# A change to a kernel

A Trainium2 kernel in raw Bass for eight cores. Each change is traced through the code before it is run; then its result is given, and at the end why.

## The inputs

From the reference program:

~~~python
kernel_name = 'mk_adj_seq_d4_adj_128_a8b0b7'
~~~

The reference program's inputs, by name, type and shape, before any split over the cores:

~~~text
x: float32 [8, 2048, 128]
adj: int32 [2048, 2048]
L0_gnn_W: float32 [128, 128]
L0_gnn_a_src: float32 [128]
L0_gnn_a_dst: float32 [128]
L0_gnn_ln_gamma: float32 [128]
L0_gnn_ln_beta: float32 [128]
L1_gnn_Wq: float32 [128, 128]
L1_gnn_Wk: float32 [128, 128]
L1_gnn_Wv: float32 [128, 128]
L1_gnn_Wo: float32 [128, 128]
L1_gnn_bo: float32 [128]
L1_gnn_ln1_g: float32 [128]
L1_gnn_ln1_b: float32 [128]
L1_gnn_W1: float32 [128, 256]
L1_gnn_b1: float32 [256]
L1_gnn_W2: float32 [256, 128]
L1_gnn_b2: float32 [128]
L1_gnn_ln2_g: float32 [128]
L1_gnn_ln2_b: float32 [128]
L2_gnn_Wq: float32 [128, 128]
L2_gnn_Wk: float32 [128, 128]
L2_gnn_Wv: float32 [128, 128]
L2_gnn_Wo: float32 [128, 128]
L2_gnn_bo: float32 [128]
L2_gnn_ln1_g: float32 [128]
L2_gnn_ln1_b: float32 [128]
L2_gnn_W1: float32 [128, 256]
L2_gnn_b1: float32 [256]
L2_gnn_W2: float32 [256, 128]
L2_gnn_b2: float32 [128]
L2_gnn_ln2_g: float32 [128]
L2_gnn_ln2_b: float32 [128]
L3_gnn_W: float32 [128, 128]
L3_gnn_a_src: float32 [128]
L3_gnn_a_dst: float32 [128]
L3_gnn_ln_gamma: float32 [128]
L3_gnn_ln_beta: float32 [128]
~~~

## The kernel

This version passes the check below. Parts that the changes do not touch are left out, as marked.

~~~python
import numpy as np
import concourse.bass as bass
from concourse import mybir
from contextlib import ExitStack
F32 = mybir.dt.float32
I32 = mybir.dt.int32
BF16 = mybir.dt.bfloat16
ONE_HOT = mybir.dt.float8e4
ALU = mybir.AluOpType
ACT = mybir.ActivationFunctionType
AX = mybir.AxisListType
CORES = 8
P = 128
N, D = 2048, 128
RT = N // P
HEADS, HD = 8, 16
FFN = 2 * D
FC = FFN // P
C = 10
EDGES = C * P
NARROW, NARROW_C = 2, 8
CUTS = {10: (0, 4, 7, 10), 9: (0, 3, 6, 9), 8: (0, 3, 6, 8), 7: (0, 3, 5, 7), 6: (0, 2, 4, 6)}
WIDE = 4
FIRST_LOADS, LATER_LOADS = 2 * 3, 2 * 2 + 2 * 14
GS = 2
GROUPS = RT // GS
PER_TILE = len(CUTS[C]) - 1
PER_GROUP = GS * PER_TILE
CHUNKS = RT * PER_TILE
W2 = GS * D
G = GS * HEADS
IDLE_PRODUCTS = 8
RING = 6
BLK = 64
NBLK = N // BLK
COL_OFS, COL_LOC, TABW = NBLK, NBLK + 1, NBLK + 2
BIG = 2.0 ** 100
TINY = 1.0e-30
SLOPE = 0.2
EPS = 1e-5
SCALE = float(HD) ** -0.5
HW = D + 2
VW = D + HEADS
ARENA = 32000
KINDS = ("gat", "tf", "tf", "gat")
def width(t):
    return C if t < RT - NARROW else NARROW_C
def cols_of(t, k):
    return range(*CUTS[width(t)][k:k + 2])
def after(eng, sem, value):
    if value > 0:
        eng.wait_ge(sem, value)
class Semaphores:
    def __init__(self, nc):
        self.nc, self.made, self.phase = nc, {}, 0
    def get(self, name):
        if name not in self.made:
            self.made[name] = self.nc.alloc_semaphore(f"{name}_phase{self.phase}")
        return self.made[name]
    def renew(self):
        if self.made:
            self.nc.clear_and_free_semaphores(list(self.made.values()))
            self.nc.all_engine_barrier()
        self.made, self.phase = {}, self.phase + 1
class Steps:
    def __init__(self, eng, sem):
        self.eng, self.sem, self.n = eng, sem, 0
    def done(self, ins):
        ins.then_inc(self.sem, 1)
        self.n += 1
        return self.n
    def wait(self):
        after(self.eng, self.sem, self.n)
    def then(self, ins):
        self.done(ins)
        self.wait()
def build(nc, a, out, layers=4):
    ctx = ExitStack()
    with ctx:
        def sb(name, shape, dt=F32):
            return ctx.enter_context(nc.sbuf_tensor(name, shape, dt))
        sems = Semaphores(nc)
        sem = sems.get
        starts = nc.dram_tensor("starts", (GROUPS, G, EDGES + 2), BF16).ap()
        kv = {L: nc.dram_tensor(f"kv{L}", (N, 2 * D), F32).ap() for L, kind in enumerate(KINDS) if kind == "tf"}
        ident = sb("ident", [P, P])
        ident_low = sb("ident_low", [P, P], BF16)
        ones = sb("ones", [P, P])
        below = sb("below", [P, P])
        eps_col = sb("eps_col", [P, 1])
        fits = sb("fits", [P, 1], I32)
        x = sb("x", [P, RT, D])
        spread_bits = sb("spread_bits", [P, RT, EDGES], ONE_HOT)
        select_bits = sb("select_bits", [P, RT, C, P], ONE_HOT)
        neighbour = sb("neighbour", [P, RT, C], I32)
        q_parts = sb("q_parts", [P, RT, 3, D], BF16)
        w = {}
        for L, kind in enumerate(KINDS):
            if kind == "tf":
                w[L] = dict(qkv=sb(f"wqkv{L}", [P, 3 * D]), wo=sb(f"wo{L}", [P, D]), w1=sb(f"w1{L}", [P, FFN]),
                            w2=sb(f"w2{L}", [P, FC, D]), b1=sb(f"b1{L}", [P, FC]), rows=sb(f"rows{L}", [1, 2, D]),
                            gb=sb(f"gb{L}", [P, 4, D]))
            else:
                w[L] = dict(w=sb(f"w{L}", [P, HW]), av=sb(f"av{L}", [P, 2]), turned=sb(f"wt{L}", [P, D]),
                            dst=sb(f"dst{L}", [P, P]), gb=sb(f"gb{L}", [P, 2, D]))
        arena = sb("arena", [P, ARENA])
        def carve(*shapes):
            at, views = 0, []
            for shape in shapes:
                size = int(np.prod(shape))
                v = arena[:, at:at + size]
                names = "abcd"[:len(shape)]
                if len(shape) > 1:
                    v = v.rearrange(f"p ({' '.join(names)}) -> p {' '.join(names)}", **dict(zip(names[:-1], shape)))
                views.append(v)
                at += size
            assert at <= ARENA, (at, ARENA)
            return views
        pair = [ctx.enter_context(nc.psum_tensor(f"pair{i}", [P, 1024], F32)) for i in range(2)]
        bank = [pair[i // 2][:, i % 2 * 512:(i % 2 + 1) * 512] for i in range(4)] + [ctx.enter_context(nc.psum_tensor(f"bank{i}", [P, 512], F32))[:] for i in range(4, 8)]
        e = dict(nc=nc, a=a, out=out, sem=sem, kv=kv, ident=ident, ident_low=ident_low, ones=ones, below=below,
                 eps_col=eps_col, fits=fits, x=x, spread_bits=spread_bits, select_bits=select_bits,
                 starts=starts, neighbour=neighbour, q_parts=q_parts, w=w, carve=carve, pair=pair, bank=bank)
        graph_attention(e, 0, True, layers == 1)
        sems.renew()
        for L in (1, 2):
            if L < layers:
                transformer(e, L, layers == L + 1)
                sems.renew()
        if layers == 4:
            graph_attention(e, 3, False, True)
            sems.renew()
    return nc
class Projection:
    def __init__(self, e, L, kind, views, banks, sem):
        self.e, self.kind, self.L, self.banks = e, kind, L, banks
        self.deep = len(banks)
        self.w = e["w"].get(L)
        self.x_turned, self.rest, self.stage, self.h, self.sj = views
        new = lambda name: sem(f"project_{name}")
        self.turned, self.copied, self.product, self.high = new("turned"), new("copied"), new("product"), new("high")
        self.rested, self.middle, self.split, self.staged = new("rested"), new("middle"), new("split"), new("staged")
        self.stored = [new("stored0"), new("stored1")]
    def turn_pe(self, pe, g, x_ready, value):
        if self.kind == "out":
            return
        A = self.banks[g % self.deep][0]
        pe.wait_ge(x_ready, value)
        after(pe, self.staged, g - self.deep + 1)
        after(pe, self.rested, g - self.deep + 1 if self.kind == "tf" else 0)
        for b in range(GS):
            tr = pe.transpose(A[:, b * P:(b + 1) * P], self.e["x"][:, GS * g + b, :], self.e["ident"][:])
        tr.then_inc(self.turned, 1)
    def turn_act(self, act, g):
        if self.kind == "out":
            return
        act.wait_ge(self.turned, g + 1)
        after(act, self.product, g - self.deep + 1)
        act.copy(self.x_turned[g % self.deep], self.banks[g % self.deep][0][:, 0:W2]).then_inc(self.copied, 1)
    def multiply_pe(self, pe, g):
        if self.kind == "out":
            return
        A, Bk = self.banks[g % self.deep]
        x_turned = self.x_turned[g % self.deep]
        pe.wait_ge(self.copied, g + 1)
        if self.kind == "tf":
            for b in range(GS):
                lhs = x_turned[:, b * P:(b + 1) * P]
                pe.matmul(A[:, W2 + b * D:W2 + (b + 1) * D], lhs, self.w["qkv"][:, 0:D], start=True, stop=True)
                mm = pe.matmul(Bk[:, b * 2 * D:(b + 1) * 2 * D], lhs, self.w["qkv"][:, D:3 * D], start=True, stop=True)
        else:
            for b in range(GS):
                pe.matmul(Bk[:, b * HW:(b + 1) * HW], x_turned[:, b * P:(b + 1) * P], self.w["w"][:], start=True, stop=True)
            mm = pe.matmul(A[:, W2:2 * W2], self.w["dst"][:], x_turned, start=True, stop=True)
        mm.then_inc(self.product, 1)
    def evacuate_act(self, act, g):
        if self.kind == "out":
            return
        A, Bk = self.banks[g % self.deep]
        act.wait_ge(self.product, g + 1)
        if self.kind == "tf":
            q = self.e["q_parts"][:, GS * g:GS * g + GS, 0, :]
            act.copy(q, A[:, W2:2 * W2].rearrange("p (b d) -> p b d", b=GS)).then_inc(self.high, 1)
            after(act, self.stored[g % 2], 16 * GS * (g // 2))
            act.copy(self.stage[:, g % 2, :], Bk).then_inc(self.staged, 1)
        else:
            act.copy(self.h[:, GS * g:GS * g + GS, :], Bk[:, 0:GS * HW].rearrange("p (b n) -> p b n", b=GS))
            act.copy(self.sj[:, g * W2:(g + 1) * W2], A[:, W2:2 * W2]).then_inc(self.staged, 1)
    def rest_dve(self, v, g):
        if self.kind != "tf":
            return
        v.wait_ge(self.high, g + 1)
        after(v, self.split, g)
        parts = self.e["q_parts"][:, GS * g:GS * g + GS]
        v.tensor_tensor(self.rest.rearrange("p (b d) -> p b d", b=GS),
                        self.banks[g % self.deep][0][:, W2:2 * W2].rearrange("p (b d) -> p b d", b=GS), parts[:, :, 0, :],
                        ALU.subtract).then_inc(self.rested, 1)
    def middle_act(self, act, g):
        if self.kind != "tf":
            return
        act.wait_ge(self.rested, g + 1)
        act.copy(self.e["q_parts"][:, GS * g:GS * g + GS, 1, :], self.rest.rearrange("p (b d) -> p b d", b=GS)
                 ).then_inc(self.middle, 1)
    def low_dve(self, v, g):
        if self.kind != "tf":
            return
        v.wait_ge(self.middle, g + 1)
        parts = self.e["q_parts"][:, GS * g:GS * g + GS]
        v.tensor_tensor(parts[:, :, 2, :], self.rest.rearrange("p (b d) -> p b d", b=GS), parts[:, :, 1, :],
                        ALU.subtract).then_inc(self.split, 1)
    def store_sp(self, sp, g, x_ready, value):
        if self.kind == "tf":
            sp.wait_ge(self.staged, g + 1)
            for b in range(GS):
                t = GS * g + b
                sp.dma_start(self.e["kv"][self.L][t * P:(t + 1) * P, :], self.stage[:, g % 2, b * 2 * D:(b + 1) * 2 * D]
                             ).then_inc(self.stored[g % 2], 16)
        if self.kind == "out":
            sp.wait_ge(x_ready, value)
            rows = self.e["out"][GS * g * P:GS * (g + 1) * P, :].rearrange("(b p) d -> p b d", p=P)
            sp.dma_start(rows, self.e["x"][:, GS * g:GS * g + GS, :]).then_inc(self.stored[g % 2], 16)
    def all_stored(self, sp):
        if self.kind != "gat":
            for s in range(2):
                sp.wait_ge(self.stored[s], 16 * (GS if self.kind == "tf" else 1) * (GROUPS // 2))
class Norm:
    def __init__(self, e, sem, name, gb, gamma, y, views, rooms=1):
        self.e, self.gamma, self.beta, self.y, self.rooms = e, gb[:, gamma, :], gb[:, gamma + 1, :], y, rooms
        self.normal, self.stats, self.mv, self.sd, self.rs = views
        self.s = {k: sem(f"{name}_{k}") for k in ("added", "counted", "moments", "roots", "inverted", "centred", "out")}
    def moments_dve(self, v, g):
        for b in range(GS):
            ins = v.bn_stats(self.stats[:, b, :], self.y(g, b))
        ins.then_inc(self.s["counted"], 1)
        v.wait_ge(self.s["counted"], g + 1)
        for b in range(GS):
            ins = v.bn_aggr(self.mv[:, GS * (g % self.rooms) + b, :], self.stats[:, b, :])
        ins.then_inc(self.s["moments"], 1)
    def root_act(self, act, g):
        act.wait_ge(self.s["moments"], g + 1)
        act.activation(self.sd, self.mv[:, :, 1], ACT.Sqrt, bias=self.e["eps_col"][:, 0:1]).then_inc(self.s["roots"], 1)
# ... lines 242 to 256 left out
def graph_attention(e, L, first, last):
    nc, a, sem, carve, bank, pair = e["nc"], e["a"], e["sem"], e["carve"], e["bank"], e["pair"]
    ident, ones, x, w = e["ident"], e["ones"], e["x"], e["w"][L]
    follow = "out" if last else "tf"
    SCORES, TURNED, ROOMS = (3, 6, 2) if first else (5, 8, 2)
    TURN = bank[0:3] if first else bank[0:3] + bank[4:7]
    SUMS = bank[3:4] if first else [bank[3], bank[7]]
# ... lines 264 to 279 left out
    LOWERED = 1 + (GROUPS if first else 1)
# ... lines 281 to 283 left out
    def has(k, lag=0):
        return 0 <= k - lag < RT
    def has_group(g):
        return 0 <= g < GROUPS
    LAG = 1 if first else 2
    copied = sem("copied")
    def copy_quarter(act, q):
        act.wait_ge(p_turned, q + 1)
        after(act, gathered, q - TURNED + 1)
        act.copy(turned[:, q % TURNED, :], TURN[q % len(TURN)]).then_inc(copied, 1)
    def load_weights(eng, layers, loaded, parts=(0, 1)):
        def rows(src):
            return src.rearrange("(a n) -> a n", a=1)
        for Lk in layers:
            pre, wk = f"L{Lk}_gnn_", e["w"][Lk]
            if KINDS[Lk] == "gat":
                loads = [(wk["w"][:, 0:D], a[pre + "W"])]
                loads += [(wk["av"][:, k:k + 1], a[pre + m].rearrange("(p a) -> p a", a=1)) for k, m in enumerate(("a_src", "a_dst"))]
                gb = ("ln_gamma", "ln_beta")
            else:
                loads = [(wk["qkv"][:, k * D:(k + 1) * D], a[pre + m]) for k, m in enumerate(("Wq", "Wk", "Wv"))]
                loads += [(wk["wo"][:], a[pre + "Wo"]), (wk["w1"][:], a[pre + "W1"]),
# ... lines 306 to 309 left out
            norms = [(wk["gb"][:, k, :], rows(a[pre + m]).broadcast_to([P, D])) for k, m in enumerate(gb)]
            for dst, src in (loads if 0 in parts else []) + (norms if 1 in parts else []):
                eng.dma_start(dst, src).then_inc(loaded, 16)
    if first:
# ... lines 314 to 336 left out
        QUADS = PER_TILE
        select_turn = lambda t, k: QUADS * (t + max(t - 1, 0) // GS) + k
        start_turn = lambda g, k: QUADS * (min(GS * (g + 1) + 1, RT) + g) + k
    with nc.Block() as block:
        @block.sync
        def _(sp):
            def load(t):
                after(sp, bias_made, t - 1)
                sp.dma_start(adj_rows[:, t % 2, :], adj_tile(t)).then_inc(adj_in[t % 2], 16)
# ... lines 346 to 369 left out
        def _(g):
            if first:
                any_dt = dict(allow_small_or_imprecise_dtypes=True)
                g.memset(ones[:], 1.0)
                g.memset(e["eps_col"][:], EPS)
                g.memset(s["start_row"], 0.0).then_inc(const_made, 1)
                g.wait_ge(const_made, 1)
                g.affine_select(out=ident[:], in_=ones[:], compare_op=ALU.is_equal, fill=0.0, base=0,
                                pattern=[[-1, P]], channel_multiplier=1).then_inc(const_made, 1)
                g.affine_select(out=e["below"][:], in_=ones[:], compare_op=ALU.is_gt, fill=0.0, base=0,
                                pattern=[[1, P]], channel_multiplier=-1)
                g.affine_select(out=s["keep64"].rearrange("p (t b) -> p t b", b=BLK),
                                in_=ones[:, 0:1].broadcast_to([P, C * BLK]).rearrange("p (t b) -> p t b", b=BLK),
                                compare_op=ALU.is_gt, fill=0.0, base=0, pattern=[[0, C], [1, BLK]], channel_multiplier=0)
                g.memset(s["ones_blk"], 1.0)
                g.iota(s["iota2"], pattern=[[2, EDGES]], base=1, channel_multiplier=0, **any_dt)
                g.iota(s["edge_id"], pattern=[[P, C]], base=0, channel_multiplier=1, **any_dt)
                g.iota(tab[:, :, COL_LOC:COL_LOC + 1], pattern=[[0, RT], [0, 1]], base=1, channel_multiplier=1, **any_dt)
                g.wait_ge(const_made, 2)
                g.tensor_copy(e["ident_low"][:], ident[:]).then_inc(const_made, 1)
            def gather_blocks(t):
                g.wait_ge(gidx_made, t + 1)
                after(g, blk_read, t - 2)
                for c in range(width(t)):
                    g.indirect_dma_start(out=s["ablk"][:, t % 3, c, :], out_offset=None, in_=adj_blocks,
                                         in_offset=bass.IndirectOffsetOnAxis(ap=s["gidx"][:, t % 4, c:c + 1], axis=0)
                                         ).then_inc(blk_in[t % 3], 16)
# ... lines 397 to 400 left out
        def _(pe):
            if first:
# ... lines 403 to 409 left out
                for k, Lk in enumerate((0, 3)):
                    mm = pe.matmul(bank[1][:, 2 * k:2 * k + 2], e["w"][Lk]["turned"][:], e["w"][Lk]["av"][:], start=True, stop=True)
                mm.then_inc(wa_made, 1)
                own_turn(1)
# ... lines 414 to 420 left out
            def prefix_sums(t):
                pe.wait_ge(counted, t + 1)
                after(pe, table_made, t)
                after(pe, tab_read, t - 2)
                pe.matmul(bank[5][:, 352:353], e["below"][:], tab[:, t, NBLK - 1:NBLK], start=True, stop=True)
                pe.matmul(bank[5][:, 353:354], ones[:], tab[:, t, NBLK - 1:NBLK], start=True, stop=True).then_inc(prefix, 1)
            def look_up(t):
                pe.wait_ge(onehot_made, t + 1)
                after(pe, tab_read, t)
                pe.wait_ge(table_made, min(t + 3, RT))
                for c in range(width(t)):
                    lhs = spread_bits[:, t, c * P:(c + 1) * P]
                    pe.matmul(bank[5][:, c * TABW:(c + 1) * TABW], lhs, s["hi"][:, t, :], start=True, stop=False)
                    mm = pe.matmul(bank[5][:, c * TABW:(c + 1) * TABW], lhs, s["lo"][:, t, :], start=False, stop=True)
                mm.then_inc(tab_ready, 1)
                for k in range(QUADS):
                    after(pe, turn_read, select_turn(t, k))
                    for c in cols_of(t, k):
                        at = (c - cols_of(t, k)[0]) * P
                        mm = pe.matmul(bank[4][:, at:at + P], spread_bits[:, t, c * P:(c + 1) * P],
                                       e["ident_low"][:], start=True, stop=True)
                    mm.then_inc(turn_full, 1)
            def turn_starts(g):
                pe.wait_ge(flags_made, GS * g + GS)
                for k in range(QUADS):
                    pe.wait_ge(turn_read, start_turn(g, k))
                    for c in cols_of(GS * g, k):
                        at = (c - cols_of(GS * g, k)[0]) * P
                        tr = pe.transpose(bank[4][0:G, at:at + P],
                                          s["flags"][:, g % 2, c].rearrange("p t h -> p (t h)"), ident[:])
                    tr.then_inc(turn_full, 1)
            def turn_probs(t, quarters):
                pe.wait_ge(raised, t + 1)
                for part in quarters:
                    q = 4 * t + part
                    after(pe, copied, q - len(TURN) + 1)
                    for j in range(4):
                        at = (4 * part + j) * P
                        tr = pe.transpose(TURN[q % len(TURN)][:, j * P:(j + 1) * P], score[:, t % SCORES, at:at + P], ident[:])
                    tr.then_inc(p_turned, 1)
            def gather_values(t, quarters):
                after(pe, norm.s["added"], t - len(SUMS) + 1)
                for part in quarters:
                    q = 4 * t + part
                    pe.wait_ge(copied, q + 1)
                    for j in range(4):
                        jt = 4 * part + j
                        mm = pe.matmul(SUMS[t % len(SUMS)][:, 0:D], turned[:, q % TURNED, j * P:(j + 1) * P], h[:, jt, 0:D],
                                       start=(jt == 0), stop=(jt == RT - 1))
                    mm.then_inc(gathered, 1)
# ... lines 471 to 490 left out
        def _(act):
# ... lines 492 to 507 left out
            def far(t):
                act.wait_ge(table_made, t + 1)
                after(act, onehot_made, t)
                edges = width(t) * P
                act.activation(s["far"][:, 0:edges], s["iota2"][:, 0:edges], ACT.Abs, bias=s["minus_sum"][:, t:t + 1]).then_inc(far_made, 1)
            def keep_rows(t):
                act.wait_ge(tab_ready, t + 1)
                after(act, based, t)
                act.copy(s["got"][:, 0:width(t)], bank[5][:, 0:width(t) * TABW].rearrange("p (c n) -> p c n", n=TABW)).then_inc(tab_read, 1)
            def keep_select(t):
                for k in range(QUADS):
                    act.wait_ge(turn_full, select_turn(t, k) + 1)
                    cols = cols_of(t, k)
                    act.copy(select_bits[:, t, cols[0]:cols[-1] + 1, :].rearrange("p c i -> p (c i)"), bank[4][:, 0:len(cols) * P],
                             saturate=False).then_inc(turn_read, 1)
            def keep_starts(g):
                for k in range(QUADS):
                    act.wait_ge(turn_full, start_turn(g, k) + 1)
                    cols = cols_of(GS * g, k)
                    if k == 0:
                        act.wait_ge(const_made, 1)
                        after(act, starts_out[g % 2], 16 * (g // 2))
                    act.activation(s["start_row"][0:G, g % 2, cols[0] * P:(cols[-1] + 1) * P], bank[4][0:G, 0:len(cols) * P], ACT.Copy, scale=-BIG
                                   ).then_inc(turn_read, 1)
            def raise_scores(t):
                act.wait_ge(shifted, t + 1)
                act.activation(score[:, t % SCORES, :], score[:, t % SCORES, :], ACT.Exp, bias=shift[:, t:t + 1],
                               accum_out=den[:, t:t + 1]).then_inc(raised, 1)
            def copy_probs(t):
                for q in range(4 * t, 4 * t + 4):
                    copy_quarter(act, q)
# ... lines 539 to 559 left out
        def _(v):
            ch = Steps(v, chain)
            tally, by_block, by_column = Steps(v, tallied), Steps(v, block_steps), Steps(v, column_steps)
            def make_bias(t):
                v.wait_ge(adj_in[t % 2], 16 * (t // 2 + 1))
                v.tensor_scalar(bias, adj_rows[:, t % 2, :], 0, -BIG, ALU.is_equal, ALU.mult).then_inc(bias_made, 1)
            def lower():
                v.tensor_scalar(si_down, h[:, :, D], SLOPE - 1.0, None, ALU.mult).then_inc(lowered, 1)
            def lower_row():
                parts = GROUPS if first else 1
                for i in range(parts):
                    if first:
                        v.wait_ge(own.staged, i + 1)
                    cols = slice(i * N // parts, (i + 1) * N // parts)
                    v.tensor_scalar(sj_low[:, cols], sj[:, cols], SLOPE, None, ALU.mult).then_inc(lowered, 1)
                lower()
            def slope(t):
                if t == 0:
                    v.wait_ge(lowered, LOWERED)
                after(v, p_turned, 4 * (t - SCORES) + 4)
                v.scalar_tensor_tensor(score[:, t % SCORES, :], sj_low, si_down[:, t:t + 1], sj, ALU.add, ALU.max).then_inc(sloped, 1)
# ... lines 581 to 602 left out
            def running_sums(t):
                if t == 0:
                    v.wait_ge(const_made, 3)
                tally.wait()
                v.tensor_tensor_scan(tab[:, t, 0:NBLK], s["ones_blk"], s["cnt"], 0.0, ALU.mult, ALU.add).then_inc(counted, 1)
            def make_table(t):
                v.wait_ge(prefix, t + 1)
                v.wait_ge(counted, t + 1)
                ch.then(v.tensor_copy(tab[:, t, COL_OFS:COL_OFS + 1], bank[5][:, 352:353]))
                v.tensor_copy(s["total"][:, t:t + 1], bank[5][:, 353:354])
                v.scalar_tensor_tensor(s["minus_sum"][:, t:t + 1], bank[5][:, 352:353], -2.0, tab[:, t, NBLK - 1:NBLK],
                                       ALU.mult, ALU.subtract)
                ch.then(v.tensor_copy(s["hi"][:, t, :], tab[:, t, :]))
                v.tensor_tensor(s["lo"][:, t, :], tab[:, t, :], s["hi"][:, t, :], ALU.subtract).then_inc(table_made, 1)
            def one_hot(t):
                v.wait_ge(far_made, t + 1)
                edges = width(t) * P
                v.tensor_scalar(spread_bits[:, t, 0:edges], s["far"][:, 0:edges], tab[:, t, NBLK - 1:NBLK], None, ALU.is_lt,
                                saturate=False).then_inc(onehot_made, 1)
            def find(t, u):
                for_block, for_column = has(t), has(u)
# ... lines 624 to 657 left out
                if for_block:
                    by_block.wait()
                    v.tensor_reduce(base, part, AX.X, ALU.max).then_inc(based, 1)
                    by_block.done(v.tensor_scalar(blk, blk, float(NBLK - 1), None, ALU.min))
                    after(v, turn_full, start_turn(g - 2, QUADS) if g >= 2 else 0)
                    v.tensor_tensor(s["flags"][:, g % 2, 0:c, b, :], over(starts, HEADS), over(unused, HEADS), ALU.max).then_inc(flags_made, 1)
                if for_column:
# ... lines 665 to 678 left out
                    v.tensor_scalar(neighbour[:, u, 0:cu], col, float(N - 1), None, ALU.min).then_inc(found, 1)
            def add_residual(t):
                v.wait_ge(raised, t + 1)
                ch.then(v.tensor_scalar(inv_den[:, t:t + 1], den[:, t:t + 1], TINY, None, ALU.max))
                ch.then(v.reciprocal(inv_den[:, t:t + 1], inv_den[:, t:t + 1]))
                v.wait_ge(gathered, 4 * t + 4)
                v.scalar_tensor_tensor(x[:, t, :], SUMS[t % len(SUMS)][:, 0:D], inv_den[:, t:t + 1], x[:, t, :], ALU.mult, ALU.add
                                       ).then_inc(norm.s["added"], 1)
            for k in range(RT + 14):
                if has(k, LAG + 2):
                    add_residual(k - LAG - 2)
                if (k - LAG - 3) % 2 == 0 and has_group((k - LAG - 3) // 2):
                    v.wait_ge(norm.s["added"], GS * ((k - LAG - 3) // 2) + GS)
                    norm.moments_dve(v, (k - LAG - 3) // 2)
                if k == 0:
                    lower_row()
                    slope(0)
                if has(k):
                    make_bias(k)
                    top_score(k)
                if first:
                    find(k - 4, k - 7)
                if first and has(k, 1):
                    make_table(k - 1)
                if first and has(k):
                    running_sums(k)
                pairs, late = divmod(k - LAG - 6, 4)
                if late < 2 and has_group(2 * pairs + late):
                    g = 2 * pairs + late
                    norm.apply_dve(v, g, x[:, GS * g:GS * g + GS, :])
                if first and has(k, 2):
                    one_hot(k - 2)
                if k % 2 == 1 and has_group((k - 11) // 2):
                    project.rest_dve(v, (k - 11) // 2)
                if k % 2 == 0 and has_group((k - 12) // 2):
                    project.low_dve(v, (k - 12) // 2)
            if first:
                for tiles in (slice(0, RT - NARROW), slice(RT - NARROW, RT)):
                    ch.then(v.tensor_scalar(s["over"][:, tiles], s["total"][:, tiles], float(width(tiles.start) * P), None, ALU.subtract))
                ch.then(v.tensor_reduce(s["row_over"], s["over"], AX.X, ALU.max))
                ch.then(v.tensor_scalar(e["fits"][:], s["row_over"], 0.0, None, ALU.is_le))
def transformer(e, L, last):
    nc, a, sem, carve, bank, pair = e["nc"], e["a"], e["sem"], e["carve"], e["bank"], e["pair"]
    ident, ones, x, w = e["ident"], e["ones"], e["x"], e["w"][L]
    q_parts, kv = e["q_parts"], e["kv"][L]
    follow = "out" if last else KINDS[L + 1]
    (h, sj, kv_ring, weighted, prod, score, turned, row_max, start_row, prob, select, o, den, o_turned, y1, normal, x1,
     x1_turned, hidden, y2, stats, mv, sd, rs, x_turned) = carve(
        (RT, HW), (N,), (RING, C, 2 * D), (4, WIDE, VW), (2, WIDE, D), (2, C, GS, HEADS), (EDGES,), (EDGES,),
        (2, EDGES // 2 + 1), (2, C, G), (2, WIDE, P), (2, GS, D), (GS, HEADS), (W2,), (W2,), (W2,), (W2,), (W2,), (FC, W2),
        (W2,), (GS, 6), (GS, 2), (GS,), (GS,), (W2,))
    stage, rest = carve((2, 4 * D), (W2,))
    start_row = start_row.bitcast(BF16)
    project_views = ([x_turned], rest, stage, h, sj)
    project = Projection(e, L + 1, follow, project_views, [(bank[2], bank[3])], sem)
    project_dense = Projection(e, L + 1, follow, project_views, [(bank[6], bank[7])], sem)
    tile_of = lambda y: lambda g, b: y[:, b * D:(b + 1) * D]
    norm1 = Norm(e, sem, "norm1", w["gb"], 0, tile_of(y1), (normal, stats, mv, sd, rs))
    norm2 = Norm(e, sem, "norm2", w["gb"], 2, tile_of(y2), (normal, stats, mv, sd, rs))
    A, Bk = bank[6], bank[7]
    SUMS = bank[5]
    kv_in = [[sem(f"kv_in{r}_{k}") for k in range(PER_TILE)] for r in range(RING)]
    start_in = [sem("start_in0"), sem("start_in1")]
    spread, prod_made, score_made, tp_full, tp_read = sem("spread"), sem("prod_made"), sem("score_made"), sem("tp_full"), sem("tp_read")
    scans, maxima_full, shifted, raised, den_put, widened, weighed, summed = (sem("scans"), sem("maxima_full"), sem("shifted"), sem("raised"), sem("den_put"),
                                                                sem("widened"), sem("weighed"), sem("summed"))
    den_steps, o_ready = sem("den_steps"), sem("o_ready")
    o_tr, o_copied, y1_prod, x1_tr, x1_copied, h_prod, h_relu, y2_prod = (
        sem(n) for n in ("o_tr", "o_copied", "y1_prod", "x1_tr", "x1_copied", "h_prod", "h_relu", "y2_prod"))
    TURNS = PER_TILE
    TURN = (bank[4], bank[2], bank[3])
    MAXIMA = bank[4][:, 0:C * G]
    def chunk_cols(t, k):
        cuts = CUTS[width(t)]
        return slice(cuts[k], cuts[k + 1])
    def edges_in(t, k):
        return 16 * sum(chunk_cols(u, k).stop - chunk_cols(u, k).start for u in range(t % RING, t + 1, RING))
    def chunk(n):
        t, k = divmod(n, PER_TILE)
        return t, t // GS, t % GS, chunk_cols(t, k)
    def chunks_of(g, part, parts):
        size = PER_GROUP // parts
        return range(PER_GROUP * g + size * part, PER_GROUP * g + size * part + size)
    class Tail:
        @staticmethod
        def turn_o_pe(pe, g):
            pe.wait_ge(o_ready, GS * g + GS)
            after(pe, norm2.s["added"], g)
            for b in range(GS):
                tr = pe.transpose(A[:, b * P:(b + 1) * P], o[:, g % 2, b, :], ident[:])
            tr.then_inc(o_tr, 1)
        @staticmethod
        def project_o_pe(pe, g):
            pe.wait_ge(o_copied, g + 1)
            for b in range(GS):
                pe.matmul(Bk[:, b * D:(b + 1) * D], o_turned[:, b * P:(b + 1) * P], w["wo"][:], start=True, stop=False)
                mm = pe.matmul(Bk[:, b * D:(b + 1) * D], ones[0:1, :], w["rows"][0:1, 0, :], start=False, stop=True)
            mm.then_inc(y1_prod, 1)
        @staticmethod
        def turn_x1_pe(pe, g):
            pe.wait_ge(norm1.s["out"], g + 1)
            for b in range(GS):
                tr = pe.transpose(A[:, b * P:(b + 1) * P], x1[:, b * D:(b + 1) * D], ident[:])
            tr.then_inc(x1_tr, 1)
        @staticmethod
        def hidden_pe(pe, g):
            pe.wait_ge(x1_copied, g + 1)
            for c in range(FC):
                mm = pe.matmul(Bk[:, c * W2:(c + 1) * W2], w["w1"][:, c * P:(c + 1) * P], x1_turned, start=True, stop=True)
            mm.then_inc(h_prod, 1)
        @staticmethod
        def feed_back_pe(pe, g):
            pe.wait_ge(h_relu, FC * g + FC)
            for b in range(GS):
                at = A[:, W2 + b * D:W2 + (b + 1) * D]
                for c in range(FC):
                    pe.matmul(at, hidden[:, c, b * P:(b + 1) * P], w["w2"][:, c, :], start=(c == 0), stop=False)
                mm = pe.matmul(at, ones[0:1, :], w["rows"][0:1, 1, :], start=False, stop=True)
            mm.then_inc(y2_prod, 1)
        @staticmethod
        def copy_o_act(act, g):
            act.wait_ge(o_tr, g + 1)
            after(act, y1_prod, g)
            act.copy(o_turned, A[:, 0:W2]).then_inc(o_copied, 1)
        @staticmethod
        def copy_x1_act(act, g):
            act.wait_ge(x1_tr, g + 1)
            after(act, h_prod, g)
            act.copy(x1_turned, A[:, 0:W2]).then_inc(x1_copied, 1)
        @staticmethod
        def hidden_act(act, g):
            after(act, y2_prod, g)
            for c in range(FC):
                act.wait_ge(h_prod, g + 1)
                act.activation(hidden[:, c, :], Bk[:, c * W2:(c + 1) * W2], ACT.Relu, bias=w["b1"][:, c:c + 1]).then_inc(h_relu, 1)
        @staticmethod
        def first_sum_dve(v, g):
            v.wait_ge(y1_prod, g + 1)
            v.tensor_tensor(y1.rearrange("p (b d) -> p b d", b=GS), Bk[:, 0:W2].rearrange("p (b d) -> p b d", b=GS),
                            x[:, GS * g:GS * g + GS, :], ALU.add).then_inc(norm1.s["added"], 1)
            v.wait_ge(norm1.s["added"], g + 1)
            norm1.moments_dve(v, g)
        @staticmethod
        def first_norm_dve(v, g):
            norm1.apply_dve(v, g, x1.rearrange("p (b d) -> p b d", b=GS))
        @staticmethod
        def second_sum_dve(v, g):
            v.wait_ge(y2_prod, g + 1)
            v.wait_ge(norm1.s["out"], g + 1)
            v.tensor_tensor(y2, A[:, W2:2 * W2], x1, ALU.add).then_inc(norm2.s["added"], 1)
            v.wait_ge(norm2.s["added"], g + 1)
            norm2.moments_dve(v, g)
        @staticmethod
        def second_norm_dve(v, g):
            norm2.apply_dve(v, g, x[:, GS * g:GS * g + GS, :])
    STEPS = PER_GROUP * (GROUPS - 1) + 27
    def due(n, lag):
        g, late = divmod(n - lag, PER_GROUP)
        return [g] if late == 0 and 0 <= g < GROUPS else []
    def edges_gpsimd(pool):
        for t in range(RT):
            r = t % RING
            after(pool, weighed, PER_TILE * (t - RING + 1))
            for k in range(PER_TILE):
                for c in range(C)[chunk_cols(t, k)]:
                    pool.indirect_dma_start(out=kv_ring[:, r, c, :], out_offset=None, in_=kv,
                                            in_offset=bass.IndirectOffsetOnAxis(ap=e["neighbour"][:, t, c:c + 1], axis=0)
                                            ).then_inc(kv_in[r][k], 16)
    def edges_sync(sp):
        for n in range(STEPS):
            for g in due(n, 0):
                after(sp, scans, 2 * (g - 2) + 2)
                sp.dma_start(start_row[0:G, g % 2, :], e["starts"][g]).then_inc(start_in[g % 2], 16)
            for g in due(n, 20):
                project.store_sp(sp, g, norm2.s["out"], g + 1)
        project.all_stored(sp)
    def edges_tensor(pe):
        def spread_queries(n):
            t, _, _, cols = chunk(n)
            after(pe, prod_made, n - 1)
            for i, c in enumerate(range(C)[cols]):
                for part in range(3):
                    mm = pe.matmul(bank[n % 2][:, i * D:(i + 1) * D], e["spread_bits"][:, t, c * P:(c + 1) * P],
                                   q_parts[:, t, part, :], start=(part == 0), stop=(part == 2))
            mm.then_inc(spread, 1)
        def turn_scores(g):
            pe.wait_ge(score_made, PER_GROUP * (g + 1))
            after(pe, shifted, g)
            after(pe, tp_read, TURNS * g)
            after(pe, project.staged, g - 2 if follow != "out" else 0)
            after(pe, project.rested, g - 2 if follow == "tf" else 0)
            for k in range(TURNS):
                for c in cols_of(GS * g, k):
                    at = (c - cols_of(GS * g, k)[0]) * P
                    tr = pe.transpose(TURN[k][0:G, at:at + P],
                                      score[:, g % 2, c].rearrange("p t h -> p (t h)"), ident[:])
                tr.then_inc(tp_full, 1)
        def turn_maxima(g):
            pe.wait_ge(scans, 2 * g + 2)
            for c in range(width(GS * g)):
                tr = pe.transpose(MAXIMA[:, c * G:(c + 1) * G], row_max[0:G, c * P:(c + 1) * P], ident[0:G, 0:G])
            tr.then_inc(maxima_full, 1)
        def sum_values(n):
            t, g, b, cols = chunk(n)
            pe.wait_ge(weighed, n + 1)
            pe.wait_ge(den_put, n + 1)
            pe.wait_ge(widened, n + 1)
            after(pe, o_ready, GS * g)
            at = SUMS[:, b * VW:(b + 1) * VW]
            for i, c in enumerate(range(C)[cols]):
                mm = pe.matmul(at, select[:, n % 2, i, :], weighted[:, n % 4, i, :], start=(c == 0), stop=(c == width(t) - 1))
            mm.then_inc(summed, 1)
        def keep_warm(n):
            if n >= CHUNKS:
                pe.wait_ge(prod_made, CHUNKS)
                for _ in range(IDLE_PRODUCTS):
                    pe.matmul(bank[0][:, 0:P], e["ident_low"][:], e["ident_low"][:], start=True, stop=True)
        def sum_part(g, part):
            for n in chunks_of(g, part, 3):
                sum_values(n)
        for n in range(STEPS):
            if n < CHUNKS:
                spread_queries(n)
            for g in due(n, 12):
                keep_warm(n)
                Tail.turn_o_pe(pe, g)
            for g in due(n, 7):
                keep_warm(n)
                turn_maxima(g)
            for g in due(n, 9):
                keep_warm(n)
                sum_part(g, 0)
            for g in due(n, 12):
                keep_warm(n)
                Tail.project_o_pe(pe, g)
            for g in due(n, 16):
                keep_warm(n)
                Tail.hidden_pe(pe, g)
            for g in due(n, 19):
                keep_warm(n)
                project.multiply_pe(pe, g)
            for g in due(n, 10):
                sum_part(g, 1)
            for g in due(n, 11):
                sum_part(g, 2)
            for g in due(n, 15):
                keep_warm(n)
                Tail.turn_x1_pe(pe, g)
            for g in due(n, 16):
                keep_warm(n)
                Tail.feed_back_pe(pe, g)
            for g in due(n, 5):
                keep_warm(n)
                turn_scores(g)
            for g in due(n, 18):
                keep_warm(n)
                pe.wait_ge(tp_read, TURNS * min(g + 3, GROUPS))
                project.turn_pe(pe, g, norm2.s["out"], g + 1)
    def edges_scalar(act):
        def copy_scores(g):
            after(act, scans, 2 * g)
            for k in range(TURNS):
                act.wait_ge(tp_full, TURNS * g + k + 1)
                cols = cols_of(GS * g, k)
                act.copy(turned[0:G, cols[0] * P:(cols[-1] + 1) * P], TURN[k][0:G, 0:len(cols) * P]).then_inc(tp_read, 1)
        def raise_scores(g):
            act.wait_ge(shifted, g + 1)
            at = prob[:, g % 2, 0:width(GS * g)].rearrange("p c g -> p (c g)")
            act.activation(at, at, ACT.Exp, scale=SCALE).then_inc(raised, 1)
            act.wait_ge(raised, g + 1)
        def prepare_sum(n):
            t, g, b, cols = chunk(n)
            many = cols.stop - cols.start
            after(act, summed, n - 1)
            act.copy(select[:, n % 2, 0:many], e["select_bits"][:, t, cols, :]).then_inc(widened, 1)
            act.copy(weighted[:, n % 4, 0:many, D:VW], prob[:, g % 2, cols, b * HEADS:(b + 1) * HEADS]).then_inc(den_put, 1)
        def prepare_part(g, part):
            for n in chunks_of(g, part, 3):
                prepare_sum(n)
        for n in range(STEPS):
            for g in due(n, 6):
                copy_scores(g)
            for g in due(n, 8):
                prepare_part(g, 0)
            for g in due(n, 26):
                project.middle_act(act, g)
            for g in due(n, 14):
                Tail.copy_x1_act(act, g)
            for g in due(n, 7):
                raise_scores(g)
            for g in due(n, 11):
                prepare_part(g, 2)
            for g in due(n, 12):
                Tail.copy_o_act(act, g)
            for g in due(n, 18):
                project.turn_act(act, g)
            for g in due(n, 8):
                prepare_part(g, 1)
            for g in due(n, 13):
                norm1.root_act(act, g)
            for g in due(n, 17):
                norm2.root_act(act, g)
            for g in due(n, 22):
                project.evacuate_act(act, g)
            for g in due(n, 14):
                Tail.hidden_act(act, g)
    def edges_vector(v):
        def score_edges(n):
            t, g, b, cols = chunk(n)
            many = cols.stop - cols.start
            r = t % RING
            v.wait_ge(kv_in[r][n % PER_TILE], edges_in(t, n % PER_TILE))
            v.wait_ge(spread, n + 1)
            after(v, score_made, n - 1)
            v.tensor_tensor(prod[:, n % 2, 0:many], bank[n % 2][:, 0:many * D].rearrange("p (c d) -> p c d", c=many),
                            kv_ring[:, r, cols, 0:D], ALU.mult).then_inc(prod_made, 1)
            v.wait_ge(prod_made, n + 1)
            if n % PER_GROUP == 0:
                after(v, shifted, g - 1)
            v.tensor_reduce(score[:, g % 2, cols, b, :], prod[:, n % 2, 0:many].rearrange("p c (h w) -> p c h w", w=HD), AX.X,
                            ALU.add).then_inc(score_made, 1)
        def sweep(g):
            v.wait_ge(tp_read, TURNS * (g + 1))
            v.wait_ge(start_in[g % 2], 16 * (g // 2 + 1))
            after(v, maxima_full, g)
            edges = width(GS * g) * P
            v.tensor_tensor_scan(row_max[0:G, 0:edges], start_row[0:G, g % 2, 0:edges], turned[0:G, 0:edges], -BIG, ALU.add, ALU.max
                                 ).then_inc(scans, 1)
            v.wait_ge(scans, 2 * g + 1)
            back = row_max[0:G, 0:edges][:, ::-1]
            v.tensor_tensor_scan(back, start_row[0:G, g % 2, 1:edges + 1][:, ::-1], back, -BIG, ALU.add, ALU.max).then_inc(scans, 1)
        def shift(g):
            v.wait_ge(maxima_full, g + 1)
            after(v, den_put, PER_GROUP * (g - 1))
            c = width(GS * g)
            v.tensor_tensor(prob[:, g % 2, 0:c].rearrange("p c g -> p (c g)"), score[:, g % 2, 0:c].rearrange("p c t h -> p (c t h)"),
                            MAXIMA[:, 0:c * G], ALU.subtract).then_inc(shifted, 1)
        def weigh(n):
            t, g, b, cols = chunk(n)
            many = cols.stop - cols.start
            v.wait_ge(raised, g + 1)
            after(v, summed, n - 3)
            v.tensor_tensor(weighted[:, n % 4, 0:many, 0:D].rearrange("p c (h w) -> p c h w", w=HD),
                            kv_ring[:, t % RING, cols, D:2 * D].rearrange("p c (h w) -> p c h w", w=HD),
                            prob[:, g % 2, cols, b * HEADS:(b + 1) * HEADS].rearrange("p c (h a) -> p c h a", a=1
                                                                                       ).broadcast_to([P, many, HEADS, HD]),
                            ALU.mult).then_inc(weighed, 1)
        def divide(g):
            at = SUMS[:, 0:GS * VW].rearrange("p (b n) -> p b n", b=GS)
            v.wait_ge(summed, PER_GROUP * (g + 1))
            v.tensor_scalar(den, at[:, :, D:VW], TINY, None, ALU.max).then_inc(den_steps, 1)
            v.wait_ge(den_steps, 2 * g + 1)
            v.reciprocal(den, den).then_inc(den_steps, 1)
            v.wait_ge(den_steps, 2 * g + 2)
            for b in range(GS):
                v.tensor_tensor(o[:, g % 2, b, :].rearrange("p (h w) -> p h w", w=HD),
                                at[:, b, 0:D].rearrange("p (h w) -> p h w", w=HD),
                                den[:, b, :].rearrange("p (h a) -> p h a", a=1).broadcast_to([P, HEADS, HD]), ALU.mult
                                ).then_inc(o_ready, 1)
        def weigh_part(g, part):
            for n in chunks_of(g, part, 3):
                weigh(n)
        for n in range(STEPS):
            if n < CHUNKS:
                score_edges(n)
            for g in due(n, 9):
                weigh_part(g, 2)
            for g in due(n, 16):
                Tail.second_sum_dve(v, g)
            for g in due(n, 7):
                weigh_part(g, 0)
            for g in due(n, 6):
                shift(g)
            for g in due(n, 11):
                divide(g)
            for g in due(n, 21):
                project.rest_dve(v, g)
            for g in due(n, 13):
                Tail.first_norm_dve(v, g)
            for g in due(n, 17):
                Tail.second_norm_dve(v, g)
            for g in due(n, 5):
                sweep(g)
            for g in due(n, 12):
                Tail.first_sum_dve(v, g)
            for g in due(n, 8):
                weigh_part(g, 1)
            for g in due(n, 26):
                project.low_dve(v, g)
    (_, _, keys_values, k_turned, adj_rows, bias, masked, weights_turned, q_tile, q_heads, head_mask, top, top_shift,
     total) = carve((RT, HW), (N,), (RT, 2 * D), (N,), (N,), (N // 2,), (N,), (N,), (D,), (HEADS, P), (HEADS,), (1,), (1,), (1,))
    adj_rows, bias = adj_rows.bitcast(I32), bias.bitcast(BF16)
    mask_made, table_in, rows_in = sem("d_mask_made"), sem("d_table_in"), sem("d_rows_in")
    k_tr, k_copied, q_steps, q_tr, q_masked, bias_made = (sem(n) for n in ("d_k_tr", "d_k_copied", "d_q_steps", "d_q_tr",
                                                                          "d_q_masked", "d_bias_made"))
    scored, masked_made, topped, top_shifted, d_raised, p_tr, p_copied, d_summed, d_steps, head_made = (
        sem(n) for n in ("d_scored", "d_masked", "d_topped", "d_shifted", "d_raised", "d_p_tr", "d_p_copied", "d_summed",
                         "d_steps", "d_head_made"))
    def dense_gpsimd(pool):
        pool.affine_select(out=head_mask, in_=ones[:, 0:HEADS], compare_op=ALU.is_ge, fill=0.0, base=0,
                           pattern=[[-HD, HEADS]], channel_multiplier=1).then_inc(mask_made, 1)
        pool.wait_ge(mask_made, 1)
        pool.affine_select(out=head_mask, in_=head_mask, compare_op=ALU.is_ge, fill=0.0, base=HD - 1,
                           pattern=[[HD, HEADS]], channel_multiplier=-1).then_inc(mask_made, 1)
    def dense_sync(sp):
        sp.dma_start(keys_values, kv.rearrange("(k p) n -> p k n", p=P)).then_inc(table_in, 16)
        for t in range(RT):
            after(sp, bias_made, t)
            sp.dma_start(adj_rows, a["adj"][t * P:(t + 1) * P, :]).then_inc(rows_in, 16)
            if t % GS == GS - 1:
                project_dense.store_sp(sp, t // GS, norm2.s["out"], t // GS + 1)
        project_dense.all_stored(sp)
    def dense_tensor(pe):
# ... lines 1092 to 1096 left out
        for t in range(RT):
# ... lines 1098 to 1100 left out
            for hd in range(HEADS):
                m = HEADS * t + hd
                after(pe, p_copied, 2 * m)
                for k in range(4):
                    mm = pe.matmul(bank[k], q_heads[:, hd, :], k_turned[:, k * 512:(k + 1) * 512], start=True, stop=True)
                mm.then_inc(scored, 1)
                pe.wait_ge(d_raised, m + 1)
# ... lines 1108 to 1116 left out
            if t % GS == GS - 1:
                g = t // GS
                after(pe, project_dense.staged, g if follow != "out" else 0)
                after(pe, project_dense.rested, g if follow == "tf" else 0)
                Tail.turn_o_pe(pe, g)
                Tail.project_o_pe(pe, g)
# ... lines 1123 to 1193 left out
    def either(eng, edges, dense):
        fit = eng.value_load(e["fits"][0:1, 0:1], min_val=0, max_val=1)
        with eng.If(fit == 1):
            edges(eng)
        with eng.Else():
            dense(eng)
    with nc.Block() as block:
        @block.gpsimd
        def _(pool):
            either(pool, edges_gpsimd, dense_gpsimd)
        @block.sync
        def _(sp):
            either(sp, edges_sync, dense_sync)
        @block.tensor
        def _(pe):
            either(pe, edges_tensor, dense_tensor)
        @block.scalar
        def _(act):
            either(act, edges_scalar, dense_scalar)
        @block.vector
        def _(v):
            either(v, edges_vector, dense_vector)
NAMES = ['x', 'adj'] + [f'L{L}_gnn_{n}' for L in (0, 3) for n in ('W', 'a_src', 'a_dst', 'ln_gamma', 'ln_beta')] + \
        [f'L{L}_gnn_{n}' for L in (1, 2) for n in ('Wq', 'Wk', 'Wv', 'Wo', 'bo', 'ln1_g', 'ln1_b', 'W1', 'b1', 'W2', 'b2',
                                                   'ln2_g', 'ln2_b')]
def node_order():
    weights = (1.0 + np.arange(N)) ** -0.5
    weights *= N / 256 / weights.mean()
    tiles, load = [[] for _ in range(RT)], [float(P * (C - width(t))) for t in range(RT)]
    for node in range(N):
        t = min((t for t in range(RT) if len(tiles[t]) < P), key=lambda t: load[t])
        tiles[t].append(node)
        load[t] += weights[node]
    return [node for tile in tiles for node in tile]
LAYERS = 4
def kernel(**inputs):
# ... lines 1230 to 1236 left out
    cores = [{**shared, 'x': np.ascontiguousarray(batch[c][order])} for c in range(CORES)]
    nc = bacc.Bacc("TRN2", target_bir_lowering=False, num_devices=CORES)
    args = {name: nc.dram_tensor(f"in_{name}", v.shape, mybir.dt.from_np(v.dtype), kind="ExternalInput").ap()
            for name, v in cores[0].items()}
    out = nc.dram_tensor("result", (N, D), F32, kind="ExternalOutput").ap()
# ... lines 1242 to 1246 left out
~~~

## The check

Each version is built for the chip and then run in the instruction-level simulator with its race detector on. The run must end, and the outputs must be finite and agree with the reference within bounds. A version can fail by a data race, a semaphore race, a deadlock, NaN or inf, wrong values, a read of memory that it has not written, or a refusal by the build. The simulator fills memory that was never written with NaN and refuses most reads of bytes that still belong to an earlier tile.

## Change 1, to the kernel above

~~~diff
--- before.py
+++ after.py
@@ -30,6 +30,7 @@
 W2 = GS * D
 G = GS * HEADS
 IDLE_PRODUCTS = 8
+FIRST_FILL, FILL = 24, 6
 RING = 6
 BLK = 64
 NBLK = N // BLK
@@ -896,9 +897,13 @@
         def sum_part(g, part):
             for n in chunks_of(g, part, 3):
                 sum_values(n)
+        def fill(n):
+            for _ in range(FIRST_FILL if n < 2 * PER_GROUP else FILL):
+                pe.matmul(SUMS[:, 3 * P:4 * P], e["ident_low"][:], e["ident_low"][:], start=False, stop=True, skip_group_check=True)
         for n in range(STEPS):
             if n < CHUNKS:
                 spread_queries(n)
+                fill(n)
             for g in due(n, 12):
                 keep_warm(n)
                 Tail.turn_o_pe(pe, g)
~~~

### Trace

1. Hunks.
 - Hunk 1 adds `FIRST_FILL, FILL = 24, 6`; only `fill` uses them.
 - Hunk 2 adds `fill(n)` in `edges_tensor`. It issues 24 matmuls per step for n < 12 and 6 per step after that, into `SUMS[:, 3 * P:4 * P]`, which is bank[5] columns 384:512, with `start=False, stop=True`. It is called after `spread_queries(n)` for n < CHUNKS = 48. No wait and no increment is added.

2. Are the operands legal? Both are `e["ident_low"]`, a BF16 [128,128] SBUF tile that gpsimd writes with `tensor_copy` in layer 0. That layer's `Block` ends, and `sems.renew()` puts an all-engine barrier, before the transformer. The output is 128 fp32 columns in one bank. The operands are legal, and `keep_warm` uses the same pair.

3. Do the fill columns overlap the sums? `at = SUMS[:, b * VW:(b + 1) * VW]` with VW = 136 and b in {0,1} covers columns 0:272. The fills cover 384:512. The bytes are disjoint, so no sum is overwritten.

4. Can the fills disturb the accumulation bits of the sums? The Trainium skill's PSUM page says that `first_mm` clears bits over the whole bank, while a write without it leaves other columns' bits alone. The fills have `start=False`, so an open sum in columns 0:272 keeps its bits. The sums' own `start=(c == 0)` clears the fill columns' bits, and the next fill then overwrites there. No engine reads columns 384:512 in the edge path, so leftover values there reach no sum. Wrong values are closed by the column ranges.

5. Are there semaphore or deadlock effects? The fills neither wait nor increment, and `spread_queries` still ends in `mm.then_inc(spread, 1)`. The counts are unchanged. PE only takes longer, so no new cycle arises.

6. Who else touches bank[5] in the edge path? DVE does, in `divide(g)`: `v.tensor_scalar(den, at[:, :, D:VW], ...)` and then two `tensor_tensor` reading `at[:, b, 0:D]`. All of these read bank 5, every partition. The same PSUM page states that a TensorE write and a VectorE read in one bank and quadrant at once collide even at disjoint columns. The ordering between fills and `divide` therefore decides.

7. How did the old code order the bank? `sum_values` has `after(pe, o_ready, GS * g)`, so PE writes bank 5 for group g only after `divide(g-1)` has finished. `fill` carries no such wait.

8. Does another wait order `fill` after `divide`? Take g = 0.
 - PE step 11 runs `spread_queries(11)`, `fill(11)`, `sum_part(0, 2)` (the sixth `summed`), then `turn_scores(1)`.
 - DVE step 11 runs `score_edges(11)`, then `divide(0)`, which waits `summed >= 6`.
 - `turn_scores(1)` waits `score_made >= 12`, which `score_edges(11)` gives before `divide(0)`. Its `shifted >= 1` and `tp_read >= 3` come from earlier work too.
 - PE step 12 runs `spread_queries(12)` with `after(pe, prod_made, 11)`, met by `score_edges(10)`. Then `fill(12)` issues 6 matmuls into bank 5.
 - Only after that comes `Tail.turn_o_pe(0)` with `pe.wait_ge(o_ready, 2)`, the first wait on `divide(0)`.
 So `fill(12)` writes bank 5 while nothing holds it behind the reads of `divide(0)`.

9. Could the opposite order hold? `divide(0)` waits only for `summed` = 6, which comes before `fill(12)` in PE order. Nothing makes it wait for the later fill either. The pair is unordered both ways.

10. A middle and a last trip. For g = 3, `divide(3)` waits `summed >= 24` after PE step 29; step 30's `fill(30)` needs only `prod_made >= 29`, from `score_edges(28)`, and precedes `wait_ge(o_ready, 8)`. For g = 5, `fill(42)` against `divide(5)` is the same. For g = 6, step 48 has no fill because n = CHUNKS; g = 7 is also free of it. Six groups in each transformer layer are exposed.

11. Could the fills before the first sums fail first? `fill(0)` to `fill(8)` precede the first `divide`, and bank 5's earlier readers ended with the previous block. They meet no other engine. The dense branch has no fill.

12. Weighing: operands, columns, bits and counts close. The unguarded `fill(6g+12)` beside `divide(g)` on bank 5 does not; it holds on every edge-path run, from g = 0 in layer 1. The forecast is a PSUM bank conflict between the PE write and the DVE read, reported as a data race.

Verdict before the run: it fails with a data race (chance of passing: 7 in 100).

### Result

The version failed with a data race.

~~~text
PsumBankConflict: PSUM bank conflict (core 0): PE WRITE(bank5) and the earlier DVE READ(bank5) both use PSUM bank 5, partitions 0-31, and nothing orders them: the earlier instruction is DVE instruction #775 and engine PE is only synchronized with DVE instructions through #774.
Prior Instruction I-13785 : DVE TensorScalarPtr wait:S[summed_phase1]>=6 out=[dt.float32@arena_set+28706:[[32000, 128], [1, 16]]] in=[dt.float32@bank5_set+128:[[512, 128], [136, 2], [1, 8]], 0.000000000000000000000000000001] op0=AluOpType.max reverse0=False op1=AluOpType.bypass reverse1=False apply_transpose=False is_tensor_scalar_addr=False is_scalar_tensor_tensor=False is_tensor_tensor_scan=False negate_second_output=False  update:S[den_steps_phase1]++1
Current Instruction I-5374 :  PE Matmult out=[dt.float32@bank5_set+384:[[512, 128], [1, 128]]] in=[dt.bfloat16@ident_low_set:[[128, 128], [1, 128]], dt.bfloat16@ident_low_set:[[128, 128], [1, 128]]] start_tensor_calc=False stop_tensor_calc=True tile_size=(128, 128) tile_position=(0, 0) 
~~~

## Trying a fix

Steps 7 and 8 found it: the PE Matmult at `bank5_set+384` is a matmul of `fill(12)`, and DVE #775, waiting `summed_phase1` >= 6, is the first read of `divide(0)`. PE knows DVE only through #774. `fill` needs `o_ready` before each group's first unguarded write.

~~~diff
--- before.py
+++ after.py
@@ -904,4 +904,6 @@
             if n < CHUNKS:
                 spread_queries(n)
+                for g in due(n, 12):
+                    pe.wait_ge(o_ready, GS * g + GS)
                 fill(n)
             for g in due(n, 12):
~~~

At step 6g+12 PE now waits for both `o_ready` increments of `divide(g)` before filling. Fills up to step 6g+17 precede the `summed` that `divide(g+1)` needs, so both sides are ordered. Deadlock is unlikely: `Tail.turn_o_pe(g)` already made this wait right after the fills, with no increment between. `start=False` still protects open sums. The remaining risk is a fault that the first one hid, such as written-bit handling of the fill columns. Chance of passing: 92 in 100.

The patched version passed the check.

The pass confirms that nothing unordered is left for the detector on bank 5 on the edge path that ran; the patched version was not run on a chip. The patch cures the fault and keeps all fills where they were. It gives up their overlap with `divide(g)` at six steps per layer, n = 12 to 42. `Tail.turn_o_pe(g)` already waited for the same `o_ready` count in that step. No other printed place needs mending.

## Why change 1 failed

The case turns on one rule, which the bank-conflict check enforces and the Trainium skill's PSUM page gives for the chip: a TensorE write and a VectorE read may not meet in one bank and quadrant, even at disjoint columns.

Before the change, `after(pe, o_ready, GS * g)` in `sum_values` kept PE's writes to bank 5 behind the reads of the previous group.

By that page a chip would be harmed where the accesses overlap: `PSUM_COLLISION` and wrong reads. Not run.

The trace in hindsight. The forecast was right. Steps 7 and 8 decided it. Step 11 is true as far as it goes but stops short: `fill(9)` also runs before `sum_part(0, 0)` in step 9, and `fill(10)` and `fill(11)` also precede the last `summed` that `divide(0)` waits for. Its conclusion holds for them too. Recounted, step 10 holds: g = 0 to 5 are exposed, since step 48 has no fill. The failing run settles the pair for g = 0 only; its message names no other group. The patched version passed with the fills still in bank 5 under `start=False`, which agrees with steps 3 and 4. No deciding step rested on left-out lines.

To carry over. When filler matmuls are added to a PSUM bank, check that waits order them against every other engine's accesses to the same quadrants of that bank, even at columns nobody shares. A wait placed after the filler in PE's program does not protect it.
